# A change to a kernel

A Trainium2 kernel in raw Bass. Each change is traced through the code before it is run; then its result is given, and at the end why.

## The inputs

The reference program's inputs, by name, type and shape:

~~~text
x: float32 [6250, 256]
src: int32 [106250]
dst: int32 [106250]
edge_attr_128: float32 [106250, 128]
edge_weight1: float32 [106250, 1]
node_vec1: float32 [6250, 1]
node_vec1_n2: float32 [6250, 1]
L0_gnn_W1: float32 [256, 512]
L0_gnn_b1: float32 [512]
L0_gnn_g1: float32 [512]
L0_gnn_bt1: float32 [512]
L0_gnn_W2: float32 [512, 256]
L0_gnn_b2: float32 [256]
L0_gnn_g2: float32 [256]
L0_gnn_bt2: float32 [256]
L0_gnn_eps_gin: float32 []
L1_gnn_Wq: float32 [256, 256]
L1_gnn_bq: float32 [256]
L1_gnn_Wk: float32 [256, 256]
L1_gnn_bk: float32 [256]
L1_gnn_Wv: float32 [256, 256]
L1_gnn_bv: float32 [256]
L1_gnn_Wo: float32 [256, 256]
L1_gnn_bo: float32 [256]
L2_gnn_z_in: float32 [512, 256]
L2_gnn_z_out: float32 [512, 256]
L2_gnn_W_cent: float32 [1, 256]
L2_gnn_b_cent: float32 [256]
L2_gnn_W_vor: float32 [1, 256]
L2_gnn_b_vor: float32 [256]
L2_gnn_W_sum: float32 [128, 256]
L2_gnn_b_sum: float32 [256]
L3_gnn_W_in: float32 [256, 256]
L3_gnn_b_in: float32 [256]
L3_gnn_W_out: float32 [256, 256]
L3_gnn_b_out: float32 [256]
L3_gnn_W_ih: float32 [768, 512]
L3_gnn_b_ih: float32 [768]
L3_gnn_W_hh: float32 [768, 256]
L3_gnn_b_hh: float32 [768]
~~~

## The kernel

This version passes the check below. Parts that the changes do not touch are left out, as marked.

~~~python
import numpy as np
import concourse.bass as bass
from concourse import mybir
from contextlib import ExitStack
F32 = mybir.dt.float32
BF16 = mybir.dt.bfloat16
I32 = mybir.dt.int32
ALU = mybir.AluOpType
ACT = mybir.ActivationFunctionType
AX = mybir.AxisListType
P = 128
N, D, E, EA = 6250, 256, 106250, 128
# ... lines 13 to 16 left out
NW = -(-N // P)
NPAD = NW * P
TAIL = N - (NW - 1) * P
NC = -(-E // P) + 1
U = 16
IT = -(-(NC - 1 + NW - 1) // U)
STEPS = IT * U
# ... lines 24 to 28 left out
GROUPS = P // HEADS
# ... lines 30 to 46 left out
class Kit:
    pass
def sbuf(nc, ctx, name, shape, dt=F32):
# ... lines 50 to 53 left out
    def take(self, shape, dt=F32):
        words = int(np.prod(shape[1:])) * (2 if dt == BF16 else 4)
        words = -(-words // 4)
        part = self.region[0:shape[0], self.at:self.at + words]
# ... lines 58 to 66 left out
def psum(nc, ctx, name, shape, dt=F32):
    return ctx.enter_context(nc.psum_tensor(name, shape, dt))
def sems(nc, k, *names):
    new = [nc.alloc_semaphore(n) for n in names]
    k.stage_sems += new
    return new
def end_stage(nc, k):
    nc.clear_and_free_semaphores(k.stage_sems)
    k.stage_sems = []
    nc.all_engine_barrier()
# ... lines 77 to 86 left out
        room = Arena(k.big[:, :])
# ... lines 88 to 92 left out
        count = room.take([NW - 1, 1])
# ... lines 94 to 116 left out
        block = ctx.enter_context(nc.Block())
        @block.sync
        def _(sp):
            sp.dma_start(last_i[:, :], dst_rows[:, P - 1:P].rearrange("c o -> o c"),
                         allow_slow_non_contiguous=True).then_inc(s_last, 16)
            sp.dma_start(k.X, x_rows.rearrange("(w p) d -> p w d", p=P)).then_inc(s_x, 16)
            sp.dma_start(k.src_p, k.src_rows).then_inc(s_x, 16)
            sp.wait_ge(s_rel, 3 * RT)
            sp.dma_start(k.key_row[P:].rearrange("(t p e) -> p t e", p=P, e=P), key_f[:, :, :]).then_inc(s_rows, 16)
            sp.dma_start(k.key_row[P - 1:P].rearrange("(a b) -> a b", a=1), low_key[:, :]).then_inc(s_rows, 16)
            sp.wait_ge(s_rows, 32)
            sp.wait_ge(s_x, 32)
# ... lines 129 to 220 left out
    room = k.binning
    bin_i = room.take([P, NC], I32)
    bin_f = room.take([P, NC])
    count = room.take([NW, 2, NC // 2])
# ... lines 225 to 238 left out
    work = Kit()
    def sync(sp, s_sum):
        sp.wait_ge(s_fill, 3)
        for q in range(BIN_OCTS):
            sp.wait_ge(s_sum, q * OCT + 1)
            sp.dma_start(k.bin_rows[q * OCT * P:(q + 1) * OCT * P, :].rearrange("(p r) d -> p (r d)", p=P),
                         fill.rearrange("p r d -> p (r d)")).then_inc(s_filled, 16)
        sp.wait_ge(s_filled, 16 * BIN_OCTS)
# ... lines 247 to 274 left out
        def step(s):
            if COUNT_AT + 2 <= s < COUNT_AT + 2 + 4 * OCTS and s % 4 == 2:
                count_bins((s - COUNT_AT - 2) // 4)
            if s == LINE_AT + 8:
                first_chunks()
            if s == LINE_AT + 16:
                windows()
            if PLACE_AT + 2 <= s < PLACE_AT + 2 + 4 * OCTS and s % 4 == 2:
                rank((s - PLACE_AT - 2) // 4)
# ... lines 284 to 338 left out
        def step(s):
            if COUNT_AT <= s < COUNT_AT + 4 * OCTS and s % 4 == 0:
                mark(0, (s - COUNT_AT) // 4)
            if s - LINE_AT in lines:
                lines[s - LINE_AT]()
            if PLACE_AT <= s < PLACE_AT + 4 * OCTS and s % 4 == 0:
                mark(1, (s - PLACE_AT) // 4)
            if PLACE_AT + 5 <= s < PLACE_AT + 5 + 4 * OCTS and s % 4 == 1:
                place((s - PLACE_AT - 5) // 4)
# ... lines 348 to 351 left out
        part = bin_i
# ... lines 353 to 361 left out
    work.sync, work.tensor, work.vector, work.finish = sync, tensor, vector, finish
# ... lines 363 to 366 left out
        room = Arena(k.side)
# ... lines 368 to 370 left out
        s_zero, s_hot, s_sum, s_acc = sems(nc, k, *(f"l0_{n}" for n in ("zero", "hot", "sum", "acc")))
        s_row, row0 = k.s_row, k.rows_before
        k.rows_before += 16 * IT
        work = bin_positions(nc, k, ctx, room)
        block = ctx.enter_context(nc.Block())
        @block.gpsimd
        def _(pool):
            for s in range(STEPS):
                u = s % U
                if u % QUAD == 0 and s >= U:
                    pool.wait_ge(s_sum, s + QUAD - U)
                pool.indirect_dma_start(ring[:, u, 0:D], None, table, bass.IndirectOffsetOnAxis(
                    ap=k.idx[:, s:s + 1], axis=0)).then_inc(s_row[u], 16)
        @block.sync
        def _(sp):
            work.sync(sp, s_sum)
        @block.tensor
        def _(pe):
            beside = work.tensor(pe)
            pe.wait_ge(s_zero, 1)
            for s in range(STEPS):
                u = s % U
                pe.wait_ge(s_row[u], row0 + 16 * (s // U + 1))
                pe.wait_ge(s_hot, s + 1)
                if s >= 4:
                    pe.wait_ge(s_acc, s - 3)
                pe.matmul(sums[u % 4][:, 0:width], onehot[:, u % HALF, :], ring[:, u, 0:width],
                          start=True, stop=True).then_inc(s_sum, 1)
                beside(s)
# ... lines 400 to 423 left out
def node_window(w):
    return bass.ds(w * D, D)
# ... lines 426 to 435 left out
    for turn in range(0, (NW - 1 - lead) // PLACES):
        for part in range(PLACES):
# ... lines 438 to 441 left out
def early(w, n):
    return isinstance(w, int) and w < n
# ... lines 444 to 485 left out
def gin_mlp(nc, k, a):
    with ExitStack() as ctx:
        g = Kit()
        room = Arena(k.side)
# ... lines 490 to 499 left out
        part = room.take([P, 2, D])
# ... lines 501 to 511 left out
        gates = room.take([P, 4, D])
# ... lines 513 to 523 left out
        s_line, s_gate, s_both = sems(nc, k, "ng_line", "ng_gate", "ng_both")
        s_sent = sems(nc, k, "ng_sent0", "ng_sent1")
        combine, turn, copy_turned, hidden, s_t = gin_front(nc, k, g, "gina", s_stat)
        with nc.Block() as block:
            @block.sync
            def _(sp):
# ... lines 530 to 532 left out
                for n, name in enumerate(("L0_gnn_b1", "L0_gnn_g1", "L0_gnn_bt1")):
                    sp.dma_start(cols[:, n, :], a[name].rearrange("o (c p) -> p (o c)", p=P),
                                 allow_slow_non_contiguous=True).then_inc(s_w, 16)
# ... lines 536 to 549 left out
            def _(pool):
                def add_gates(w, slot, nodes):
                    pool.wait_ge(s_gate, w + 1)
                    if not early(w, 2):
                        pool.wait_ge(s_sent[slot], (w - slot) * 8)
                    pool.tensor_tensor(both[:, slot, :], gates[:, slot * 2, :], gates[:, slot * 2 + 1, :],
                                       ALU.add).then_inc(s_both, 1)
                over_windows(pool, (add_gates, 0))
            @block.vector
            def _(dve):
# ... lines 560 to 564 left out
                def measure(w, slot, nodes):
                    dve.wait_ge(s_t, w + 3)
                    for m in range(4):
                        ins = dve.bn_stats(stats[:, m, bass.ds(w * 6, 6)], g.tps[slot][:, m * P:m * P + nodes])
# ... lines 569 to 592 left out
            def _(pe):
                turn_z, hidden_t = turn(pe), hidden(pe)
                pe.wait_ge(s_w, 16 * 15)
                over_windows(pe, (turn_z, 0), (hidden_t, 1))
            @block.scalar
            def _(act):
                def gate(w, slot, nodes):
                    act.wait_ge(s_line, w * 2 + 2)
                    act.activation(gates[:, slot * 2:slot * 2 + 2, :], gates[:, slot * 2:slot * 2 + 2, :],
                                   ACT.Sigmoid).then_inc(s_gate, 1)
                over_windows(act, (gate, 2), (copy_turned(act), 0))
                act.wait_ge(s_norm1, 4)
                act.activation(root1[:, :], moments[:, :, 1], ACT.Sqrt, bias=k.eps[:, 0:1]).then_inc(s_root, 1)
        combine, turn, copy_turned, hidden, s_t = gin_front(nc, k, g, "ginb", s_act1)
        with nc.Block() as block:
            @block.gpsimd
            def _(pool):
                pool.memset(total[:, :], 0.0).then_inc(s_tot, 2)
                def column_sums(w, slot, nodes):
                    pool.wait_ge(s_usq, w + 1)
                    pool.wait_ge(s_tot, w * 2 + 2)
                    pool.sem_inc(s_tick, 1)
                    pool.tensor_tensor(total[0:nodes, 0:D], total[0:nodes, 0:D], k.acc[0:nodes, sum_window(w)],
                                       ALU.add).then_inc(s_tot, 1)
                    pool.tensor_tensor(total[0:nodes, D:2 * D], total[0:nodes, D:2 * D], squares[0:nodes, slot, :],
                                       ALU.add).then_inc(s_tot, 1)
                over_windows(pool, (column_sums, 4))
# ... lines 620 to 651 left out
            def _(act):
                act.sem_inc(s_act1, 2)
                def activate(w, slot, nodes):
                    act.wait_ge(s_t, w + 3)
                    act.wait_ge(s_x, w + 1)
                    for m in range(4):
                        ins = act.activation(act1[:, slot, m * P:(m + 1) * P], g.tps[slot][:, m * P:(m + 1) * P],
# ... lines 659 to 670 left out
            def _(pe):
                pe.sem_inc(s_x, 2)
                turn_z, hidden_t = turn(pe), hidden(pe)
                def product(w, slot, nodes):
                    pe.wait_ge(s_act1, w + 3)
                    pe.wait_ge(s_u, w + 1)
                    for m in range(4):
                        ins = pe.matmul(ups[slot][:, 0:D], act1[:, slot, m * P:(m + 1) * P], w2[:, m, :],
# ... lines 679 to 686 left out
def gin_close_and_project(nc, k, a):
    with ExitStack() as ctx:
        room = Arena(k.sims[:, 2 * D:])
# ... lines 690 to 693 left out
        turned = room.take([P, 2, D])
        kv = room.take([P, 2, 2 * D])
        part = room.take([P, 2, D])
# ... lines 697 to 701 left out
        s_w, s_part, s_res, s_mom, s_root, s_inv, s_new, s_kept, s_zps, s_zt, s_qkv, s_kv, s_tick = sems(
# ... lines 703 to 705 left out
        block = ctx.enter_context(nc.Block())
        @block.sync
        def _(sp):
            sp.dma_start(wq[:, :, :], a["wq_t"].rearrange("(c p) m -> p c m", p=P)).then_inc(s_w, 16)
            sp.dma_start(wkv[:, :, 0:D], a["wk_t"].rearrange("(c p) m -> p c m", p=P)).then_inc(s_w, 16)
            sp.dma_start(wkv[:, :, D:], a["wv_t"].rearrange("(c p) m -> p c m", p=P)).then_inc(s_w, 16)
            for n, name in enumerate(("L1_gnn_bq", "L1_gnn_bk", "L1_gnn_bv")):
                sp.dma_start(bias[:, n * D:(n + 1) * D], a[name].to_broadcast([P, D])).then_inc(s_w, 16)
            def send(w, slot, nodes):
                sp.wait_ge(s_kv, w + 1)
                sp.dma_start(k.kv_rows[bass.ds(w * P, P), :], kv[:, slot, :]).then_inc(s_out[slot], 16)
            over_windows(sp, (send, 0))
            sp.wait_ge(s_out[0], 16 * (NW + 1) // 2)
            sp.wait_ge(s_out[1], 16 * (NW // 2))
# ... lines 720 to 749 left out
        def _(pool):
            def norm(w, slot, nodes):
                here = part[:, slot, :]
                pool.wait_ge(s_new, w + 1)
                pool.sem_inc(s_tick, 1)
                pool.tensor_tensor(here, k.acc[:, sum_window(w)], k.norm2[:, 0:D], ALU.mult).then_inc(s_part, 1)
                pool.wait_ge(s_part, w * 2 + 1)
                pool.tensor_tensor(here, here, k.norm2[:, D:2 * D], ALU.add).then_inc(s_part, 1)
            over_windows(pool, (norm, 0))
        @block.tensor
        def _(pe):
# ... lines 761 to 763 left out
            def turn(w, slot, nodes):
                pe.wait_ge(s_new, w + 3)
                pe.wait_ge(s_zt, w + 1)
                for c in range(2):
                    ins = pe.transpose(zps[slot][:, c * P:(c + 1) * P], new[:, slot, c * P:(c + 1) * P], k.ident[:, :])
                ins.then_inc(s_zps, 1)
            def project(w, slot, nodes):
# ... lines 771 to 778 left out
                for c in range(2):
                    ins = pe.matmul(kps[slot][:, :], turned[:, slot, c * P:(c + 1) * P], wkv[:, c, :], start=(c == 0),
# ... lines 781 to 798 left out
def edge_scores(nc, k):
    with ExitStack() as ctx:
        room = Arena(k.acc)
# ... lines 802 to 813 left out
        block = ctx.enter_context(nc.Block())
        @block.gpsimd
        def _(pool):
            for s in range(STEPS):
                u = s % U
                if u % QUAD == 0:
                    pool.wait_ge(s_prod, s + QUAD)
                    pool.wait_ge(s_stored, s + QUAD)
                pool.indirect_dma_start(ring[:, u, :], None, k.kv_rows, bass.IndirectOffsetOnAxis(
                    ap=k.idx[:, s:s + 1], axis=0)).then_inc(s_row[u], 16)
# ... lines 824 to 839 left out
        def _(pe):
            def turn(it, u):
# ... lines 842 to 857 left out
        def _(act):
            act.sem_inc(s_hot, 4)
            for it in range(0, IT):
                for u in range(U):
                    act.wait_ge(s_turn, it * U + (HALF + u + 1))
                    act.wait_ge(s_q, it * U + (u + 1))
                    act.copy(onehot[:, u % 4, :], tps[u % 4][:, 0:P]).then_inc(s_hot, 1)
# ... lines 865 to 900 left out
        pool.indirect_dma_start(k.bin_rows, bass.IndirectOffsetOnAxis(ap=k.place[:, c:c + 1], axis=0),
                                k.staging[:, g % 2, j, :], None).then_inc(k.s_spread[g % 2], 16)
def softmax_weights(nc, k):
    T = 5
    STEPS_OF_SCAN = 9
    with ExitStack() as ctx:
        room = Arena(k.big[:, 0:NW * AW + NW * D - 2 * OCT * ER])
# ... lines 908 to 921 left out
        s_key, s_mask, s_stage, s_turn, s_in, s_c, s_edge, s_row, s_col, s_back, s_bturn, s_out = sems(
# ... lines 923 to 929 left out
        block = ctx.enter_context(nc.Block())
        @block.gpsimd
        def _(pool):
            for g in range(EARLY_OCTS):
                spread_oct(pool, k, g)
        @block.sync
        def _(sp):
            sp.dma_start(one, keys(0)).then_inc(s_key, 16)
            sp.dma_start(two, keys(-1)).then_inc(s_key, 16)
            for g in range(EARLY_OCTS // 2):
                load_oct(sp, k, g)
            sp.wait_ge(s_c, STEPS_OF_SCAN)
            sp.dma_start(three, keys(0)).then_inc(s_key, 16)
            sp.dma_start(two, keys(1)).then_inc(s_key, 16)
            for g in range(EARLY_OCTS // 2, EARLY_OCTS + 2):
                load_oct(sp, k, g)
# ... lines 946 to 962 left out
        def _(pe):
            pe.sem_inc(s_turn, T)
            def turn(base):
# ... lines 966 to 981 left out
        def _(dve):
# ... lines 983 to 999 left out
            def scan(n, out, key, near, data, lead, tail, done):
# ... lines 1001 to 1025 left out
                to, of = (slice(1, GROUPS), slice(0, GROUPS - 1)) if n == 0 else (slice(0, GROUPS - 1), slice(1, GROUPS))
# ... lines 1027 to 1047 left out
def weighted_sums(nc, k):
    with ExitStack() as ctx:
        room = Arena(k.side[:, 0:NW * D - 2 * OCT * ER])
# ... lines 1051 to 1054 left out
        s_hot, s_weight, s_side, s_sum, s_acc, s_zero = sems(
            nc, k, *(f"ws_{n}" for n in ("hot", "weight", "side", "sum", "acc", "zero")))
        s_v = sems(nc, k, *(f"ws_v{q}" for q in range(U // 2)))
        block = ctx.enter_context(nc.Block())
        @block.sync
        def _(sp):
            for s in range(0, STEPS, 2):
                u = s % U
                if s >= U:
                    sp.wait_ge(s_weight, s + 2 - U)
                sp.dma_start(ring[:, u:u + 2, :], k.v_edge[s * P:(s + 2) * P, :].rearrange(
                    "(s p) d -> p s d", p=P)).then_inc(s_v[u // 2], 16)
        @block.scalar
        def _(act):
            for s in range(STEPS):
                if s >= 4:
                    act.wait_ge(s_sum, s - 3)
                act.copy(weighted[:, s % 4, D:], k.sims[:, s * HEADS:(s + 1) * HEADS]).then_inc(s_side, 1)
                g = EARLY_OCTS + 2 + s // 10
                if s % 10 == 9 and g < OCTS:
                    load_oct(act, k, g)
        @block.gpsimd
        def _(pool):
            for g in range(EARLY_OCTS, OCTS):
                spread_oct(pool, k, g)
            for n in range(2):
                pool.wait_ge(k.s_spread[n], 16 * OCT * OCTS // 2)
        @block.tensor
        def _(pe):
            for s in range(STEPS):
                pe.wait_ge(s_weight, s + 1)
                pe.wait_ge(s_side, s + 1)
                pe.wait_ge(s_hot, s + 1)
                if s >= 4:
                    pe.wait_ge(s_acc, s - 3)
                pe.matmul(sums[s % 4][:, 0:AW], onehot[:, s % HALF, :], weighted[:, s % 4, :],
                          start=True, stop=True).then_inc(s_sum, 1)
# ... lines 1092 to 1126 left out
def attr_sums(nc, k):
    RING = 3
    with ExitStack() as ctx:
        room = Arena(k.sims)
# ... lines 1131 to 1134 left out
        s_one, s_src, s_rel, s_hot, s_sum, s_acc, s_zero = sems(
# ... lines 1136 to 1138 left out
        block = ctx.enter_context(nc.Block())
        @block.sync
        def _(sp):
            for q in range(BIN_OCTS):
                if q >= RING:
                    sp.wait_ge(s_sum, (q - RING + 1) * OCT)
                    sp.wait_ge(s_src, 2 * (q - RING + 1))
                sp.dma_start(ring[:, q % RING, :, 0:ER], k.bin_rows[q * OCT * P:(q + 1) * OCT * P, :].rearrange(
                    "(p r) d -> p r d", p=P)).then_inc(s_in[q % RING], 16)
        @block.tensor
        def _(pe):
            pe.wait_ge(s_one, 1)
            for s in range(STEPS):
                q, r = s // OCT, s % OCT
                if r == 0:
                    pe.wait_ge(s_in[q % RING], 16 * (q // RING + 1))
                pe.wait_ge(s_hot, s + 1)
                if s >= 4:
                    pe.wait_ge(s_acc, s - 3)
                pe.matmul(sums[s % 4][:, 0:EW], onehot[:, s % HALF, :], ring[:, q % RING, r, 2:2 + EW],
                          start=True, stop=True).then_inc(s_sum, 1)
        @block.vector
        def _(dve):
# ... lines 1162 to 1173 left out
            def add(s, win):
                dve.wait_ge(s_sum, s + 1)
                if s:
                    dve.wait_ge(s_acc, s)
                here = acc[:, bass.ds(win * EW, EW)]
                dve.tensor_tensor(here, sums[s % 4][:, 0:EW], here, ALU.add).then_inc(s_acc, 1)
# ... lines 1180 to 1192 left out
def attend_close(nc, k, a):
    S = 4
    with ExitStack() as ctx:
        room = Arena(k.sims)
        wo = room.take([P, 2, D])
# ... lines 1198 to 1204 stand in the diff
        stats = room.take([P, S * 2 * 9])
        gates = room.take([P, S, D])
        sets = Arena(k.side[:, NW * EW:])
        attr = k.attr_acc.rearrange("p w d -> p (w d)")
        z = sets.take([P, S * 2, D])
        b_sum = sets.take([P, D])
        agg = sets.take([P, S, D])
        agg_t = room.take([P, S, D])
        part = sets.take([P, S, D])
        tps = [psum(nc, ctx, f"ac_t{i}", [P, 512]) for i in range(2)]
        ops = [psum(nc, ctx, f"ac_o{i}", [P, 512]) for i in range(2)]
        sps = [psum(nc, ctx, f"ac_s{i}", [P, 512]) for i in range(2)]
        pps = [psum(nc, ctx, f"ac_p{i}", [P, 512]) for i in range(2)]
        x = k.X.rearrange("p w d -> p (w d)")
        s_w, s_share, s_agg, s_turn, s_turned, s_out, s_part, s_mom1, s_mom2, s_root1, s_root2, s_inv1, s_inv2, s_two, \
# ... lines 1220 to 1227 stand in the diff
        over = lambda engine, *stages: over_windows(engine, *stages, slots=S)
        turns = lambda w, slot, per: (w - slot) * (16 * per // S)
        moments = lambda slot, n: stats[:, (slot * 2 + n) * 9:(slot * 2 + n) * 9 + 9]
        @block.sync
        def _(sp):
            sp.dma_start(wo[:, :, :], a["wo_t"].rearrange("(c p) m -> p c m", p=P)).then_inc(s_w, 16)
            sp.dma_start(bo[:, :], a["L1_gnn_bo"]).then_inc(s_w, 16)
            sp.dma_start(w_sum, a["L2_gnn_W_sum"]).then_inc(s_w, 16)
            sp.dma_start(b_sum, a["L2_gnn_b_sum"].to_broadcast([P, D])).then_inc(s_w, 16)
            def load(w, slot, nodes):
                if not early(w, S):
                    sp.wait_ge(s_proj, w - (S - 1))
                sp.dma_start(gates[:, slot, :], k.node_gates[bass.ds(w * P, P), :]).then_inc(s_gate[slot], 16)
            def send(w, slot, nodes):
                sp.wait_ge(s_new, w + 1)
                sp.dma_start(k.x3_rows[bass.ds(w * P, P), :], x[:, node_window(w)]).then_inc(s_sent, 16)
            over(sp, (load, 0), (send, 6))
            sp.wait_ge(s_sent, 16 * NW)
        @block.gpsimd
        def _(pool):
            def fetch(w, slot, nodes):
                pool.wait_ge(s_index, 2)
                if not early(w, S):
                    pool.wait_ge(s_proj, w - (S - 1))
                pool.sem_inc(s_tick, 1)
                for n, table in enumerate((a["L2_gnn_z_in"], a["L2_gnn_z_out"])):
                    pool.indirect_dma_start(z[:, slot * 2 + n, :], None, table, bass.IndirectOffsetOnAxis(
                        ap=index[:, n, w:w + 1], axis=0)).then_inc(k.s_z[slot], 16)
            def add_fetched(w, slot, nodes):
                here = z[:, slot * 2, :]
# ... lines 1258 to 1264 stand in the diff
        @block.tensor
        def _(pe):
            pe.wait_ge(s_w, 16 * 4)
            def turn(w, slot, nodes):
                pe.wait_ge(s_agg, w + 1)
                if not early(w, 2):
                    pe.wait_ge(s_turned, w - 1)
                for c in range(2):
                    ins = pe.transpose(tps[slot % 2][:, c * P:(c + 1) * P], agg[:, slot, c * P:(c + 1) * P], k.ident[:, :])
                ins.then_inc(s_turn, 1)
            def project(w, slot, nodes):
                pe.wait_ge(s_turned, w + 1)
                if not early(w, 2):
                    pe.wait_ge(s_part, (w - 2) * 2 + 1)
                for c in range(2):
                    pe.matmul(ops[slot % 2][:, 0:D], agg_t[:, slot, c * P:(c + 1) * P], wo[:, c, :], start=(c == 0), stop=False)
                pe.matmul(ops[slot % 2][:, 0:D], k.ones[0:1, :], bo[:, :], start=False, stop=True).then_inc(s_out, 1)
            def turn_banks(w, slot, nodes):
                if not early(w, 2):
                    pe.wait_ge(s_bturned, w - 1)
# ... lines 1285 to 1297 stand in the diff
        def _(act):
            def copy_turned(w, slot, nodes):
                act.wait_ge(s_turn, w + 1)
                if not early(w, S):
                    act.wait_ge(s_out, w - (S - 1))
                act.copy(agg_t[:, slot, :], tps[slot % 2][:, 0:D]).then_inc(s_turned, 1)
                act.wait_ge(s_bturn, w + 1)
                if not early(w, S):
                    act.wait_ge(s_proj, w - (S - 1))
                act.copy(sum_t[:, slot, :], sps[slot % 2][:, 0:P]).then_inc(s_bturned, 1)
# ... lines 1308 to 1315 left out
            over(act, (second_root, 3), (first_root, 2), (copy_turned, 0))
        @block.vector
        def _(dve):
            dve.tensor_scalar(share[:, :, :], k.acc.rearrange("p (w d) -> p w d", d=AW)[:, :, D:], 0.5, None,
                              ALU.max).then_inc(s_share, 1)
            dve.tensor_scalar(quarter[:, :], k.eps[:, :], 0.25, None, ALU.mult).then_inc(s_share, 1)
            dve.wait_ge(s_share, 2)
            dve.reciprocal(share[:, :, :], share[:, :, :]).then_inc(s_share, 1)
            dve.tensor_copy(k.count_out[:, :], k.attr_acc[:, :, EA]).then_inc(s_count, 1)
            dve.tensor_scalar(index[:, 0, :], k.count_in[:, :], float(DEGMAX), None, ALU.min).then_inc(s_index, 1)
            dve.wait_ge(s_count, 1)
            dve.tensor_scalar(index[:, 1, :], k.count_out[:, :], float(DEGMAX), None, ALU.min).then_inc(s_index, 1)
# ... lines 1328 to 1337 stand in the diff
                shares = share.rearrange("p w h -> p (w h)")[:, bass.ds(w * HEADS, HEADS)]
                dve.tensor_tensor(agg[:, slot, :].rearrange("p (h d) -> p h d", h=HEADS),
                                  k.acc[:, sum_window(w)].rearrange("p (h d) -> p h d", h=HEADS),
                                  shares.unsqueeze(2).to_broadcast([P, HEADS, HD]), ALU.mult).then_inc(s_agg, 1)
            def add(w, slot, nodes):
                dve.wait_ge(s_out, w + 1)
                dve.tensor_tensor(part[:, slot, :], ops[slot % 2][:, 0:D], x[:, node_window(w)], ALU.add).then_inc(s_part, 1)
            def measure_first(w, slot, nodes):
                dve.wait_ge(s_part, w * 2 + 1)
                dve.sem_inc(k.s_hold, 1)
                dve.bn_stats(moments(slot, 0)[:, 0:6], part[:, slot, :]).then_inc(s_part, 1)
# ... lines 1349 to 1352 left out
            def first_inverse(w, slot, nodes):
                st = moments(slot, 0)
                dve.wait_ge(s_root1, w + 1)
                dve.reciprocal(st[:, 8:9], st[:, 8:9]).then_inc(s_inv1, 1)
            def twice(w, slot, nodes):
                here, st = part[:, slot, :], moments(slot, 0)
                dve.wait_ge(s_inv1, w + 1)
                dve.tensor_scalar(here, here, st[:, 6:7], st[:, 8:9], ALU.subtract, ALU.mult).then_inc(s_two, 1)
            def add_terms(w, slot, nodes):
                here = part[:, slot, :]
                dve.wait_ge(s_two, w * 2 + 1)
                dve.wait_ge(s_proj, w + 1)
                dve.tensor_tensor(here, here, pps[slot % 2][:, 0:D], ALU.add).then_inc(s_term, 1)
            def measure_second(w, slot, nodes):
                dve.wait_ge(s_term, w + 1)
                dve.sem_inc(k.s_hold, 1)
                dve.bn_stats(moments(slot, 1)[:, 0:6], part[:, slot, :]).then_inc(s_two, 1)
# ... lines 1370 to 1373 left out
            def second_inverse(w, slot, nodes):
                st = moments(slot, 1)
                dve.wait_ge(s_root2, w + 1)
                dve.reciprocal(st[:, 8:9], st[:, 8:9]).then_inc(s_inv2, 1)
            def close(w, slot, nodes):
                st = moments(slot, 1)
                dve.wait_ge(s_inv2, w + 1)
                dve.tensor_scalar(x[:, node_window(w)], part[:, slot, :], st[:, 6:7], st[:, 8:9], ALU.subtract,
                                  ALU.mult).then_inc(s_new, 1)
            over(dve, (count, 0), (first_inverse, 3), (divide, 0), (twice, 3), (add, 2), (add_terms, 3),
# ... lines 1384 to 1389 stand in the diff
    w.hidden = room.take([P, 2, H3])
    w.ways = room.take([P, 4, H3])
    w.ways_bias = room.take([P, 2, H3])
# ... lines 1393 to 1449 stand in the diff
    state = room.take([P, 2, D])
    turned = room.take([P, 4 * P])
    gates = room.take([P, 4 * D])
    bias = room.take([P, 4 * D])
    bias_hh = room.take([P, 2 * D])
    tps = psum(nc, ctx, "gp_t", [P, 512])
    gps = [psum(nc, ctx, f"gp_g{i}", [P, 512]) for i in range(2)]
    s_b, s_bias, s_rows, s_turn, s_turned, s_mm, s_gate, s_out = sems(
        nc, k, *(f"gp_{n}" for n in ("b", "bias", "rows", "turn", "turned", "mm", "gate", "out")))
    s_state = sems(nc, k, "gp_state0", "gp_state1")
    work = Kit()
    def sync(sp):
        sp.dma_start(bias[:, 0:H3], k.gate_bias[0].to_broadcast([P, H3])).then_inc(s_b, 16)
        sp.dma_start(bias[:, H3:], k.gate_bias[1][:, 2 * D:].to_broadcast([P, D])).then_inc(s_b, 16)
        sp.dma_start(bias_hh[:, :], k.gate_bias[1][:, 0:2 * D].to_broadcast([P, 2 * D])).then_inc(s_b, 16)
        for it in range(NW + 1):
# ... lines 1466 to 1469 left out
            if it:
                sp.wait_ge(s_gate, it * 6)
                sp.dma_start(k.gate_rows[(it - 1) * P:it * P, :], gates).then_inc(s_out, 16)
        sp.wait_ge(s_out, 16 * NW)
    half, last = slice(0, 2 * D), slice(2 * D, H3)
    def vector(dve):
# ... lines 1476 to 1478 left out
        def bias_of(it, way, part, before):
            dve.wait_ge(s_gate, it * 6 + before)
            dve.scalar_tensor_tensor(out=gates[:, part], in0=w.ways_bias[:, way, part],
                                     scalar=w.met[:, way, it:it + 1], in1=gates[:, part], op0=ALU.mult,
                                     op1=ALU.add).then_inc(s_gate, 1)
        def step(it, u):
            if u == 10:
                dve.wait_ge(s_mm, it * 2 + 1)
                if it:
                    dve.wait_ge(s_out, it * 16)
                dve.tensor_tensor(gates[:, half], gps[0][:, :], bias[:, half], ALU.add).then_inc(s_gate, 1)
            if u in (11, 12):
                bias_of(it, u - 11, half, u - 10)
            if u == 14:
                dve.wait_ge(s_mm, it * 2 + 2)
                dve.tensor_tensor(gates[:, 2 * D:], gps[1][:, :], bias[:, 2 * D:], ALU.add).then_inc(s_gate, 1)
# ... lines 1495 to 1497 left out
        return step
    def tensor(pe):
        def step(it, u):
            if u == 4:
# ... lines 1502 to 1505 left out
                for n in range(4):
                    left = rows if n < 2 else state[:, it % 2, :]
                    ins = pe.transpose(tps[:, n * P:(n + 1) * P], left[:, n % 2 * P:(n % 2 + 1) * P], k.ident[:, :])
                ins.then_inc(s_turn, 1)
            if 6 <= u < 14:
                bank, c = (u - 6) // 4, (u - 6) % 4
                left = turned[:, c * P:(c + 1) * P]
                right = w.ways[:, 2 + c, :] if c < 2 else w.hidden[:, c - 2, :]
                if c == 0:
                    pe.wait_ge(s_turned, it + 1)
                    if it:
                        pe.wait_ge(s_gate, it * 6 - (5 if bank == 0 else 2))
                if bank == 0:
                    ins = pe.matmul(gps[0][:, :], left, right[:, 0:2 * D], start=(c == 0), stop=(c == 3))
                else:
                    at = 0 if c < 2 else D
                    ins = pe.matmul(gps[1][:, at:at + D], left, right[:, 2 * D:], start=(c % 2 == 0), stop=(c % 2 == 1))
# ... lines 1523 to 1529 stand in the diff
                act.wait_ge(s_turn, it)
                act.sem_inc(k.s_hold, 1)
            act.activation(rows, k.acc[:, sum_window(it)], ACT.Copy, scale=w.share[:, 1, it:it + 1]).then_inc(s_rows, 1)
            act.wait_ge(s_turn, it + 1)
# ... lines 1534 to 1542 stand in the diff
        onehot = room.take([P, HALF, P])
        sums = [psum(nc, ctx, f"l3_sums{i}", [P, 512]) for i in range(4)]
# ... lines 1545 to 1551 stand in the diff
        def _(pool):
            for t in range(2 * STEPS):
                u, s = t % U, t % STEPS
                index = k.idx2 if t < STEPS else k.idx
                if u % QUAD == 0 and t >= U:
                    pool.wait_ge(s_sum, t + QUAD - U)
                pool.indirect_dma_start(ring[:, u, :], None, k.x3_rows, bass.IndirectOffsetOnAxis(
# ... lines 1559 to 1570 stand in the diff
                pe.wait_ge(s_row[u], row0 + 16 * (t // U + 1))
                pe.wait_ge(s_hot, t + 1)
                if t >= 4:
# ... lines 1574 to 1579 stand in the diff
        def _(dve):
            def hot(t):
                node = (k.rel2 if t < STEPS else k.dst)[:, t % STEPS:t % STEPS + QUAD]
                if t >= HALF:
                    dve.wait_ge(s_sum, t + QUAD - HALF)
                compare(dve, k, onehot[:, t % HALF:t % HALF + QUAD, :], None, node).then_inc(s_hot, QUAD)
            def add(t, win):
                here = k.acc[:, bass.ds(win * AW, D)] if t < STEPS else inward[:, bass.ds(win * D, D)]
                dve.wait_ge(s_sum, t + 1)
                if t:
                    dve.wait_ge(s_acc, t)
# ... lines 1591 to 1603 stand in the diff
                    hot(t + QUAD)
                add(t, win[u])
                if 0 <= it < NW:
                    beside(it, u)
def gru_close(nc, k, a):
    w = k.gate
    S = 4
    GROUP = 4
    with ExitStack() as ctx:
        room = Arena(k.side)
# ... lines 1614 to 1616 left out
        gates = room.take([P, S, 4 * D])
        part = room.take([P, S, D])
# ... lines 1619 to 1622 left out
        tps = [psum(nc, ctx, f"gr_t{i}", [P, 512]) for i in range(2)]
        gps = [psum(nc, ctx, f"gr_g{i}", [P, 2 * 512]) for i in range(2)]
        inward = k.X.rearrange("p w d -> p (w d)")
        x = k.big[:, 0:NW * D]
        s_mean, s_turn, s_turned, s_mm, s_gate, s_cand, s_tanh, s_new, s_mom, s_kept, s_root, s_inv, s_done, \
            s_out = sems(nc, k, *(f"gr_{n}" for n in (
                "mean", "turn", "turned", "mm", "gate", "cand", "tanh", "new", "mom", "kept", "root", "inv",
                "done", "out")))
        s_in = sems(nc, k, *(f"gr_in{i}" for i in range(S)))
        block = ctx.enter_context(nc.Block())
        over = lambda engine, *stages: over_windows(engine, *stages, slots=S)
        turns = lambda w_, slot: (w_ - slot) * (32 // S)
        @block.sync
        def _(sp):
            def load(w_, slot, nodes):
                if not early(w_, S):
                    sp.wait_ge(s_mom, w_ - (S - 1))
                sp.dma_start(gates[:, slot, :],
                             k.gate_rows[bass.ds(w_ * P, P), :]).then_inc(s_in[slot], 16)
# ... lines 1642 to 1651 left out
        def _(pe):
            def turn(w_, slot, nodes):
# ... lines 1654 to 1656 left out
                for c in range(2):
                    ins = pe.transpose(tps[slot % 2][:, c * P:(c + 1) * P], mean[:, slot, c * P:(c + 1) * P], k.ident[:, :])
                ins.then_inc(s_turn, 1)
            def products(w_, slot, nodes):
                pe.wait_ge(s_turned, w_ + 1)
                for lo, hi, used, count in ((0, 2 * D, s_gate, 1), (2 * D, H3, s_cand, 3)):
# ... lines 1663 to 1665 left out
                    for c in range(2):
                        ins = pe.matmul(out, mean_t[:, slot, c * P:(c + 1) * P], w.ways[:, c, lo:hi], start=(c == 0),
                                        stop=(c == 1 and lo > 0))
                    if lo == 0:
                        pe.wait_ge(s_in[slot], turns(w_, slot) + 32)
                        ins = pe.matmul(out, k.ident[:, :], gates[:, slot, lo:hi], start=False, stop=True)
# ... lines 1672 to 1732 left out
def build(nc, k, a):
    with ExitStack() as ctx:
        k.ctx = ctx
# ... lines 1736 to 1746 left out
        k.X = k.xs[:, :, :]
        k.big = sbuf(nc, ctx, "big", [P, NW * AW + NW * D])
        k.acc = k.big[:, 0:NW * AW]
        k.side = k.big[:, NW * AW:NW * AW + NW * D]
        k.sims = sbuf(nc, ctx, "sims", [P, STEPS * HEADS])[:, :]
        k.dst = sbuf(nc, ctx, "dst_tab", [P, ROWS])
        k.count_in = sbuf(nc, ctx, "count_in", [P, NW])
        k.count_out = sbuf(nc, ctx, "count_out", [P, NW])
# ... lines 1755 to 1761 left out
        k.binning = Arena(k.sims)
# ... lines 1763 to 1765 left out
        k.attr_acc = k.side[:, 0:NW * EW].rearrange("p (w d) -> p w d", d=EW)
        k.ident = sbuf(nc, ctx, "ident", [P, P])
# ... lines 1768 to 1774 left out
        k.s_row = [nc.alloc_semaphore(f"s_row{u}") for u in range(U)]
# ... lines 1776 to 1780 left out
        end_stage(nc, k)
        first_gather(nc, k, a["x"])
        end_stage(nc, k)
        gin_mlp(nc, k, a)
        end_stage(nc, k)
        gin_close_and_project(nc, k, a)
        end_stage(nc, k)
        edge_scores(nc, k)
        end_stage(nc, k)
        softmax_weights(nc, k)
        end_stage(nc, k)
        weighted_sums(nc, k)
        end_stage(nc, k)
        attr_sums(nc, k)
# ... lines 1795 to 1803 stand in the diff
def padded(rows, shape, fill):
    out = np.full(shape, fill, rows.dtype)
    out.reshape((-1,) + rows.shape[1:])[:rows.shape[0]] = rows
    return out
def kernel(**inputs):
# ... lines 1809 to 1830 left out
    for name in ("in", "out"):
        lay[f"L3_gnn_W_{name}"] = host[f"L3_gnn_W_{name}"]
        lay[f"L3_gnn_b_{name}"] = host[f"L3_gnn_b_{name}"].reshape(-1, 1)
    for name in ("ih", "hh"):
        lay[f"w_{name}_t"] = np.ascontiguousarray(host[f"L3_gnn_W_{name}"].T)
# ... lines 1836 to 1845 left out
~~~

## The check

Each version is built for the chip and then run in the instruction-level simulator with its race detector on. The run must end, and the outputs must be finite and agree with the reference within bounds. A version can fail by a data race, a semaphore race, a deadlock, NaN or inf, wrong values, a read of memory that it has not written, or a refusal by the build. The simulator fills memory that was never written with NaN and refuses most reads of bytes that still belong to an earlier tile.

## Change 1, to the kernel above

~~~diff
--- before.py
+++ after.py
@@ -1198,7 +1198,6 @@
         w_sum = room.take([P, D])
         bo = room.take([1, D])
         sum_t = room.take([P, S, P])
-        degree = room.take([P, S, P])
         index = room.take([P, 2, NW], I32)
         quarter = room.take([P, 1])
         share = room.take([P, NW, HEADS])
@@ -1220,8 +1219,8 @@
             s_new, s_sent = sems(nc, k, *(f"ac_{n}" for n in (
                 "w", "share", "agg", "turn", "turned", "out", "part", "mom1", "mom2", "root1", "root2", "inv1", "inv2",
                 "two", "new", "sent")))
-        s_count, s_index, s_diag, s_bturn, s_bturned, s_proj, s_term, s_tick, s_fetched = sems(
-            nc, k, *(f"nt_{n}" for n in ("count", "index", "diag", "turn", "turned", "proj", "term", "tick",
+        s_count, s_index, s_bturn, s_bturned, s_proj, s_term, s_tick, s_fetched = sems(
+            nc, k, *(f"nt_{n}" for n in ("count", "index", "turn", "turned", "proj", "term", "tick",
                                          "fetched")))
         s_gate = sems(nc, k, *(f"nt_gate{i}" for i in range(S)))
         block = ctx.enter_context(nc.Block())
@@ -1258,7 +1257,7 @@
                 pool.wait_ge(k.s_z[slot], turns(w, slot, 2) + 32)
                 pool.sem_inc(s_tick, 1)
                 pool.tensor_tensor(here, here, z[:, slot * 2 + 1, :], ALU.add).then_inc(s_fetched, 1)
-                pool.wait_ge(s_gate[slot], turns(w, slot, 1) + 16)
+                pool.wait_ge(s_count, w + 2)
                 pool.wait_ge(s_fetched, w * 2 + 1)
                 pool.tensor_tensor(here, here, gates[:, slot, :], ALU.add).then_inc(s_fetched, 1)
             over(pool, (fetch, 0), (add_fetched, 1))
@@ -1285,13 +1284,11 @@
                 pe.transpose(sps[slot % 2][:, 0:P], attr[:, w * EW:w * EW + EA], k.ident[:, :]).then_inc(s_bturn, 1)
             def project_sums(w, slot, nodes):
                 pe.wait_ge(s_bturned, w + 1)
-                pe.wait_ge(s_diag, w + 1)
                 pe.wait_ge(s_fetched, w * 2 + 2)
                 if not early(w, 2):
                     pe.wait_ge(s_term, w - 1)
                 out = pps[slot % 2][:, 0:D]
                 pe.matmul(out, sum_t[:, slot, :], w_sum[:, :], start=True, stop=False)
-                pe.matmul(out, degree[:, slot, :], b_sum, start=False, stop=False)
                 pe.matmul(out, k.ident[:, :], z[:, slot * 2, :], start=False, stop=True).then_inc(s_proj, 1)
             over(pe, (turn, 0), (project, 1), (turn_banks, 0), (project_sums, 2))
         @block.scalar
@@ -1328,10 +1325,9 @@
             dve.wait_ge(s_share, 3)
             dve.wait_ge(s_w, 16 * 4)
             def count(w, slot, nodes):
-                if not early(w, S):
-                    dve.wait_ge(s_proj, w - (S - 1))
-                dve.tensor_scalar(degree[:, slot, :], k.ident[:, :], k.count_out[:, bass.ds(w, 1)], None,
-                                  ALU.mult).then_inc(s_diag, 1)
+                dve.wait_ge(s_gate[slot], turns(w, slot, 1) + 16)
+                dve.scalar_tensor_tensor(out=gates[:, slot, :], in0=b_sum, scalar=k.count_out[:, w:w + 1],
+                                         in1=gates[:, slot, :], op0=ALU.mult, op1=ALU.add).then_inc(s_count, 1)
             def divide(w, slot, nodes):
                 if not early(w, S):
                     dve.wait_ge(s_turn, w - (S - 1))
@@ -1384,6 +1380,8 @@
                  (measure_first, 2), (second_inverse, 4), (measure_second, 3), (first_moments, 2), (close, 4),
                  (second_moments, 3))
 H3 = 3 * D
+FOLD_AT = 36
+CLEAR_TURN = IT - NW
 def gate_weights(k):
     w = Kit()
     room = Arena(k.sims)
@@ -1393,57 +1391,66 @@
     w.share = room.take([P, 2, NW])
     w.met = room.take([P, 2, NW])
     return w
-def fold_weights(nc, k, a):
-    w = k.gate = gate_weights(k)
-    with ExitStack() as ctx:
-        room = Arena(k.side)
-        w_ih = room.take([P, 4, H3])
-        w_dir = room.take([P, 4, D])
-        b_dir = room.take([P, 4])
-        b_wide = room.take([P, 4, P])
-        fps = [psum(nc, ctx, f"fw_{i}", [P, 2, 512]) for i in range(3)]
-        s_w, s_wide, s_mm, s_read, s_share = sems(nc, k, "fw_w", "fw_wide", "fw_mm", "fw_read", "fw_share")
-        block = ctx.enter_context(nc.Block())
-        jobs = [(way, part) for way in range(2) for part in range(3)]
-        @block.sync
-        def _(sp):
-            sp.dma_start(w_ih[:, :, :], a["w_ih_t"].rearrange("(c p) m -> p c m", p=P)).then_inc(s_w, 16)
-            for n, name in enumerate(("in", "out")):
-                sp.dma_start(w_dir[:, 2 * n:2 * n + 2, :],
-                             a[f"L3_gnn_W_{name}"].rearrange("(c p) m -> p c m", p=P)).then_inc(s_w, 16)
-                sp.dma_start(b_dir[:, 2 * n:2 * n + 2], a[f"L3_gnn_b_{name}"].rearrange("(c p) o -> p (c o)", p=P),
-                             allow_slow_non_contiguous=True).then_inc(s_w, 16)
-            sp.dma_start(w.hidden[:, :, :], a["w_hh_t"].rearrange("(c p) m -> p c m", p=P)).then_inc(s_w, 16)
-            sp.wait_ge(s_w, 16 * 6)
-        @block.tensor
-        def _(pe):
-            pe.wait_ge(s_w, 16 * 6)
-            pe.wait_ge(s_wide, 4)
-            for n, (way, part) in enumerate(jobs):
-                if n >= 3:
-                    pe.wait_ge(s_read, n - 2)
-                for lo, hi in ((0, 2 * D), (2 * D, H3)):
-                    for c in range(2):
-                        left = b_wide[:, way * 2 + c, :] if part == 2 else w_dir[:, way * 2 + c, part * P:(part + 1) * P]
-                        ins = pe.matmul(fps[n % 3][:, lo // (2 * D), 0:hi - lo], left, w_ih[:, way * 2 + c, lo:hi],
-                                        start=(c == 0), stop=(c == 1))
+def fold_weights(nc, k, a, gps):
+    w = k.gate
+    room = Arena(k.X.rearrange("p w d -> p (w d)"))
+    w_ih = room.take([P, 4, H3])
+    w_dir = room.take([P, 4, D])
+    b_dir = room.take([P, 4])
+    b_wide = room.take([P, 4, P])
+    s_w, s_wide, s_mm, s_read, s_share = sems(nc, k, "fw_w", "fw_wide", "fw_mm", "fw_read", "fw_share")
+    jobs = [(way, part) for way in range(2) for part in range(3)]
+    work = Kit()
+    def sync(sp):
+        sp.dma_start(w_ih[:, :, :], a["w_ih_t"].rearrange("(c p) m -> p c m", p=P)).then_inc(s_w, 16)
+        for n, name in enumerate(("in", "out")):
+            sp.dma_start(w_dir[:, 2 * n:2 * n + 2, :],
+                         a[f"L3_gnn_W_{name}"].rearrange("(c p) m -> p c m", p=P)).then_inc(s_w, 16)
+            sp.dma_start(b_dir[:, 2 * n:2 * n + 2], a[f"L3_gnn_b_{name}"].rearrange("(c p) o -> p (c o)", p=P),
+                         allow_slow_non_contiguous=True).then_inc(s_w, 16)
+        sp.dma_start(w.hidden[:, :, :], a["w_hh_t"].rearrange("(c p) m -> p c m", p=P)).then_inc(s_w, 16)
+    def tensor(pe):
+        def step(t):
+            n, part_of = (t - FOLD_AT) // 8, (t - FOLD_AT) % 8
+            if not 0 <= n < len(jobs) or part_of >= 4:
+                return
+            way, part = jobs[n]
+            h, c = part_of // 2, part_of % 2
+            lo, hi = ((0, 2 * D), (2 * D, H3))[h]
+            if n == 0 and part_of == 0:
+                pe.wait_ge(s_w, 16 * 6)
+                pe.wait_ge(s_wide, 4)
+            if c == 0 and n:
+                pe.wait_ge(s_read, 2 * n - 1 + h)
+            left = b_wide[:, way * 2 + c, :] if part == 2 else w_dir[:, way * 2 + c, part * P:(part + 1) * P]
+            ins = pe.matmul(gps[h][:, 0:hi - lo], left, w_ih[:, way * 2 + c, lo:hi], start=(c == 0), stop=(c == 1))
+            if c == 1:
                 ins.then_inc(s_mm, 1)
-        @block.scalar
-        def _(act):
-            for n, (way, part) in enumerate(jobs):
-                act.wait_ge(s_mm, n + 1)
-                to = w.ways_bias[:, way, :] if part == 2 else w.ways[:, way * 2 + part, :]
-                act.copy(to, fps[n % 3][:, :, :].rearrange("p b d -> p (b d)")[:, 0:H3]).then_inc(s_read, 1)
-        @block.vector
-        def _(dve):
-            dve.wait_ge(s_w, 16 * 6)
-            for n in range(4):
+        return step
+    def scalar(act):
+        for n, (way, part) in enumerate(jobs):
+            to = w.ways_bias[:, way, :] if part == 2 else w.ways[:, way * 2 + part, :]
+            for h, (lo, hi) in enumerate(((0, 2 * D), (2 * D, H3))):
+                act.wait_ge(s_mm, 2 * n + 1 + h)
+                act.copy(to[:, lo:hi], gps[h][:, 0:hi - lo]).then_inc(s_read, 1)
+    def vector(dve):
+        def step(t):
+            n = t - FOLD_AT + 8
+            if n == 0:
+                dve.wait_ge(s_w, 16 * 6)
+            if 0 <= n < 4:
                 dve.tensor_scalar(b_wide[:, n, :], k.ones[:, :], b_dir[:, n:n + 1], None, ALU.mult).then_inc(s_wide, 1)
-            for n, count in enumerate((k.count_in, k.count_out)):
-                dve.tensor_scalar(w.met[:, n, :], count[:, :], 1.0, None, ALU.min)
-                dve.tensor_scalar(w.share[:, n, :], count[:, :], 1.0, None, ALU.max).then_inc(s_share, 1)
-            dve.wait_ge(s_share, 2)
-            dve.reciprocal(w.share[:, :, :], w.share[:, :, :])
+            if n in (4, 5):
+                count = (k.count_in, k.count_out)[n - 4]
+                dve.tensor_scalar(w.met[:, n - 4, :], count[:, :], 1.0, None, ALU.min)
+                dve.tensor_scalar(w.share[:, n - 4, :], count[:, :], 1.0, None, ALU.max).then_inc(s_share, 1)
+            if n == 6:
+                dve.wait_ge(s_share, 2)
+                dve.reciprocal(w.share[:, :, :], w.share[:, :, :]).then_inc(s_share, 1)
+        return step
+    work.sync, work.tensor, work.scalar, work.vector = sync, tensor, scalar, vector
+    work.s_share, work.s_read = s_share, s_read
+    return work
 def gate_parts(nc, k, ctx, room):
     w = k.gate
     rows = room.take([P, D])
@@ -1523,7 +1530,8 @@
                 if c == 3:
                     ins.then_inc(s_mm, 1)
         return step
-    def scalar(act, s_acc):
+    def scalar(act, s_acc, s_share):
+        act.wait_ge(s_share, 3)
         act.wait_ge(s_acc, STEPS)
         for it in range(NW):
             if it:
@@ -1534,9 +1542,9 @@
             if it:
                 act.wait_ge(s_mm, it * 2)
             act.copy(turned, tps[:, :]).then_inc(s_turned, 1)
-    work.sync, work.vector, work.tensor, work.scalar = sync, vector, tensor, scalar
+    work.sync, work.vector, work.tensor, work.scalar, work.gps = sync, vector, tensor, scalar, gps
     return work
-def last_gathers(nc, k):
+def last_gathers(nc, k, a):
     with ExitStack() as ctx:
         room = Arena(k.side)
         ring = room.take([P, U, D])
@@ -1545,7 +1553,9 @@
         s_hot, s_sum, s_acc, s_clear = sems(nc, k, *(f"l3_{n}" for n in ("hot", "sum", "acc", "clear")))
         s_row, row0 = k.s_row, k.rows_before
         k.rows_before += 2 * 16 * IT
+        k.gate = gate_weights(k)
         work = gate_parts(nc, k, ctx, room)
+        fold = fold_weights(nc, k, a, work.gps)
         inward = k.X.rearrange("p w d -> p (w d)")
         block = ctx.enter_context(nc.Block())
         @block.gpsimd
@@ -1559,12 +1569,15 @@
                     ap=index[:, s:s + 1], axis=0)).then_inc(s_row[u], 16)
         @block.sync
         def _(sp):
+            fold.sync(sp)
             work.sync(sp)
         @block.scalar
         def _(act):
-            work.scalar(act, s_acc)
+            fold.scalar(act)
+            work.scalar(act, s_acc, fold.s_share)
         @block.tensor
         def _(pe):
+            fold_beside = fold.tensor(pe)
             beside = work.tensor(pe)
             for t in range(2 * STEPS):
                 u, it = t % U, (t - STEPS) // U
@@ -1574,6 +1587,7 @@
                     pe.wait_ge(s_acc, t - 3)
                 pe.matmul(sums[u % 4][:, 0:D], onehot[:, u % HALF, :], ring[:, u, :],
                           start=True, stop=True).then_inc(s_sum, 1)
+                fold_beside(t)
                 if 0 <= it < NW:
                     beside(it, u)
         @block.vector
@@ -1591,13 +1605,17 @@
                 dve.tensor_tensor(here, sums[t % 4][:, 0:D], here, ALU.add).then_inc(s_acc, 1)
             hot(0)
             dve.memset(k.acc[:, :], 0.0)
+            fold_beside = fold.vector(dve)
             beside = work.vector(dve)
             for t in range(2 * STEPS):
                 u, it = t % U, (t - STEPS) // U
                 if u == 0:
                     win = load_steps(nc, dve, k.bin_win if t < STEPS else k.win, t % STEPS // U, NW - 1)
-                if u == 3 and t // U < NW:
-                    dve.memset(inward[:, node_window(t // U)], 0.0).then_inc(s_clear, 1)
+                if u == 3 and CLEAR_TURN <= t // U < IT:
+                    if t // U == CLEAR_TURN:
+                        dve.wait_ge(fold.s_read, 12)
+                    dve.memset(inward[:, node_window(t // U - CLEAR_TURN)], 0.0).then_inc(s_clear, 1)
+                fold_beside(t)
                 if t == STEPS:
                     dve.wait_ge(s_clear, NW)
                 if u % QUAD == 0 and t + QUAD < 2 * STEPS:
@@ -1795,9 +1813,7 @@
         end_stage(nc, k)
         attend_close(nc, k, a)
         end_stage(nc, k)
-        fold_weights(nc, k, a)
-        end_stage(nc, k)
-        last_gathers(nc, k)
+        last_gathers(nc, k, a)
         end_stage(nc, k)
         gru_close(nc, k, a)
         end_stage(nc, k)
~~~

### Trace

1. Hunks in order.
 - attend_close drops `degree` and `s_diag`. Pool's gate wait becomes `s_count`. PE loses one matmul. DVE `count` becomes a `scalar_tensor_tensor` on `gates`.
 - `FOLD_AT = 36` and `CLEAR_TURN = IT - NW` are new.
 - `fold_weights` becomes a Kit of steps over an Arena on `k.X`, with `gps` as its PSUM.
 - `scalar` of gate_parts waits `s_share` 3.
 - last_gathers builds `k.gate` and the fold, calls the fold on SP, ACT, PE and DVE, and moves the `inward` clears.
 - build drops the separate stage and its barrier.

2. Constants: NW = 49, NC = 831 + 1 = 832, IT = ceil(879/16) = 55, STEPS = 880, CLEAR_TURN = 6, H3 = 768.

3. Is the new `count` fed? It waits `s_gate[slot], turns(w, slot, 1) + 16`, that is (w-slot)*4+16. For w=0 this is 16, for w=4 it is 32, and for w=48 (slot 0) it is 208, the 13th load of slot 0. `b_sum` is the fourth `s_w` DMA, and DVE has `dve.wait_ge(s_w, 16 * 4)` before. `count_out` is written by the tensor_copy with `s_count`, and DVE waits `s_count` 1 before the windows. Operands are SBUF fp32 starting at partition 0 with a [P,1] scalar; the form matches `bias_of`. All fed.

4. Does `s_count, w + 2` mean window w? The tensor_copy gives 1 and count(0) gives 2; count(48) gives 50 and Pool waits 50. Only DVE increments it, in order. Pool's lost `s_gate` wait is covered because DVE passed it before incrementing.

5. Can the reload of `gates` overtake? load(w) waits `s_proj` w-3, so window w-4 is projected. That needs `s_fetched` 2(w-4)+2, which needs Pool's add, which needs DVE's count. The next `s_gate` increment is therefore also behind DVE's wait. Values: the dropped product diag(count)·b_sum equals count times the broadcast row of `b_sum`, now added to the gates before Pool adds them to `z`. The PE group keeps start on the first matmul and stop on the last.

6. Is there a cycle at tick w? `count(w)` needs load(w), hence project_sums(w-4), which needs `s_term` w-5, add_terms(w-6). On DVE add_terms is stage 3, so window w-6 ran at tick w-3. SP's earlier send(w-7) needs close(w-7), at tick w-3. Pool's add_fetched(w-4) ran after fetch(w-3), which needs project_sums(w-7). No cycle. The removed `s_proj` wait in `count` guarded only `degree`, which is gone.

7. Fold buffers in `k.X`: 4*768 + 4*256 + 4 + 4*128 = 4612 words of 49*256 = 12544, overlaying windows 0 to 18 of `inward`. Is old X still needed? attend_close ends SP on `s_sent` 16*NW, and end_stage puts a barrier behind it. The passing version cleared X from turn 0 without a wait. The stage's gathers read `k.x3_rows`.

8. `gate_weights` now runs first in last_gathers, ahead of `gate_parts`, which reads `k.gate`; it only takes space in `k.sims`, the same region as before. `work.gps` is set before `fold_weights` receives it. PSUM: sums 4, tps 1, gps 2, so 7 of 8 banks.

9. DMAs on `s_w`: w_ih 1, w_dir 2, b_dir 2, hidden 1, total 96. DVE waits 96 at t = 28 (n=0), PE at t = 36. Both test the full total, which the Trainium skill requires before DMA data counts as landed.

10. DVE fold: t=28..31 write `b_wide` 0..3 (`s_wide` 4), t=32 and 33 write met and share (`s_share` 2), t=34 waits 2 and does the reciprocal (3). Does PE at t=36 stall DVE? PE waits `s_hot` 37 first, from hot(36), issued at DVE t=32, after t=31. DVE at t=31 needs only `s_sum` from steps before 36. No cycle.

11. PE fold: job n at t = 36+8n to 39+8n; the last, n=5, ends at t=79. `s_mm` after (n,h) is 2n+h+1, at most 12. ACT waits `2 * n + 1 + h`: the same number. Is a bank overwritten before its copy? For n=1, h=0 the wait is `s_read` 1, the copy of (0,0); h=1 waits 2, the copy of (0,1). For n=5 they are 9 and 10, the copies of (4,0) and (4,1). PE and ACT thus never share a gps bank at once. Each group holds its bank alone, with 512 or 256 columns; the intervening `sums` matmuls use other banks, so their start flags do not clear these bits.

12. Do the clears hit live weights? The first is at turn 6, u=3, t=99, behind `dve.wait_ge(fold.s_read, 12)`. Copy 12 follows `s_mm` 12, so all PE reads are over. DVE by t=99 has fed PE past t=79, so this wait ends. Clears run on turns 6 to 54, windows 0 to 48, giving `s_clear` 49; the last is at t=867, before the wait at t=880.

13. Who guards the folded results without the old barrier? PE reads `w.ways` and rewrites `gps` from t=886. DVE passed `s_read` 12 at t=99, and PE waits `s_hot` from later DVE work, so PE is ordered behind the ACT copies. DVE reads `ways_bias` behind its own `s_read` wait. `w.hidden` is behind PE's `s_w` wait. ACT reads `w.share` after `s_share` 3.

14. `w.met` carries no increment of its own: does bias_of see it? Each met write is followed by a share write that increments `s_share`, and DVE waits 2 at t=34. DVE is strict FIFO per the Trainium skill's PSUM page, so the met writes precede. The first read is at t=891, hundreds of DVE instructions later.

15. ACT runs fold.scalar before work.scalar. work.scalar first waits `s_acc` 880, long after t=79, so no PE or DVE step needs ACT sooner than it can serve. Final semaphore values (`s_w` 96, `s_wide` 4, `s_mm` 12, `s_read` 12, `s_share` 3) each meet a wait before the stage clears them.

16. Nothing found breaks on any schedule. The riskiest new access is the clear of `inward` over `w_ih`, closed by `dve.wait_ge(fold.s_read, 12)`. The left-out lines of gate_parts keep a small doubt. The forecast is a pass.

Verdict before the run: it passes the check (chance of passing: 87 in 100).

### Result

The version passed the check. It also gave the right result on a Trainium2 chip.

## Why change 1 passed

A near version deadlocked:

~~~text
DeadlockException: Deadlock detected!
simulate(): machine quiescent with 20 timeline(s) still parked — deadlock:
  Core 0: PL is stuck at I-94640 (EventSemaphore, just before kernel.py:1262): nt_count (Sem141) is 1 and must be >= 2. Everything found on this core that adds to it has run; DVE I-96620 (TensorCopy, kernel.py:1321) is the last in program order.
  Core 0: ACT is 
~~~

From that version to this one:

~~~diff
--- before.py
+++ after.py
@@ -1325,4 +1325,8 @@
             dve.wait_ge(s_share, 3)
             dve.wait_ge(s_w, 16 * 4)
+            def count(w, slot, nodes):
+                dve.wait_ge(s_gate[slot], turns(w, slot, 1) + 16)
+                dve.scalar_tensor_tensor(out=gates[:, slot, :], in0=b_sum, scalar=k.count_out[:, w:w + 1],
+                                         in1=gates[:, slot, :], op0=ALU.mult, op1=ALU.add).then_inc(s_count, 1)
             def divide(w, slot, nodes):
                 if not early(w, S):
@@ -1373,5 +1377,5 @@
                 dve.tensor_scalar(x[:, node_window(w)], part[:, slot, :], st[:, 6:7], st[:, 8:9], ALU.subtract,
                                   ALU.mult).then_inc(s_new, 1)
-            over(dve, (first_inverse, 3), (divide, 0), (twice, 3), (add, 2), (add_terms, 3),
+            over(dve, (count, 0), (first_inverse, 3), (divide, 0), (twice, 3), (add, 2), (add_terms, 3),
                  (measure_first, 2), (second_inverse, 4), (measure_second, 3), (first_moments, 2), (close, 4),
                  (second_moments, 3))
~~~

The change moves the `b_sum` term from a PE matmul to DVE, which must now finish before Pool reads `gates`. Pool's own `s_gate` wait is replaced by `pool.wait_ge(s_count, w + 2)`, so DVE must supply one increment per window.

`count` does that. It waits `s_gate[slot], turns(w, slot, 1) + 16` (16 for w=0, 208 for w=48), adds the scaled `b_sum` in place and increments `s_count`. The earlier tensor_copy gives 1, so window w reaches w+2, and w=48 reaches 50. Each Pool read therefore follows the load and the DVE write. The rule is from the code: a wait needs enough increments from an instruction that can still run.

The near version lacks both the `count` function and its `(count, 0)` stage. Its message says that `nt_count` "is 1 and must be >= 2" and that DVE's TensorCopy is the last adder: w=0 in `add_fetched` never passes. Without Pool's `s_fetched` 2, `project_sums` cannot run, and DVE's `add_terms` waits on `s_proj`.

The simulator and a chip run both gave the right result. The near version on a chip: not run.

The trace in hindsight. Step 4 decided it: the tensor_copy gives 1, `count(0)` gives 2 and `count(48)` gives 50, exactly what Pool awaits. The near version's stuck value of 1 confirms that count. Steps 5 and 6 close the buffer reuse and the cycle, though step 6 follows only some of the PE and ACT stages between.

Step 15's "first" is loose: `work.scalar` waits `s_share` 3, which DVE gives at t=34, before it waits `s_acc` 880.

Step 10's "hot(36), issued at DVE t=32" rests on QUAD being 4, which is not printed; PE's `s_acc` wait of 33 at t=36, met by add(32), orders PE behind t=31 without it. The pass settles step 16's doubt over the left-out gate_parts lines for the simulator, and the chip run gave the right result too.

To carry over. When a consumer's wait is moved from a load's semaphore to a new producer's, check that the producer is defined, is in its engine's stage list and itself waits on the load, and count its increments, including any earlier ones, against the wait for the first and last window.
